# A change to a kernel

A Trainium2 kernel in raw Bass. Each change is traced through the code before it is run; then its result is given, and at the end why.

## The inputs

From the reference program:

~~~python
kernel_name = 'mk_prb_d4_jaxref_r4_b03d82'
~~~

The reference program's inputs, by name, type and shape:

~~~text
L0_attn_x: float32 [8, 512, 256]
L0_attn_time_decay: float32 [256]
L0_attn_time_first: float32 [256]
L0_attn_time_shift: float32 [1, 1, 256]
L0_attn_Wk: float32 [256, 256]
L0_attn_Wv: float32 [256, 256]
L0_attn_Wr: float32 [256, 256]
L0_attn_Wck: float32 [256, 1024]
L0_attn_Wcv: float32 [1024, 256]
L0_attn_Wcr: float32 [256, 256]
L0_attn_ln1_g: float32 [256]
L0_attn_ln1_b: float32 [256]
L0_attn_ln2_g: float32 [256]
L0_attn_ln2_b: float32 [256]
L0_ffn_input_ids: int32 [2, 128]
L0_ffn_gate_w: float32 [16, 256]
L0_ffn_gate_b: float32 [16]
L0_ffn_w13: float32 [16, 256, 256]
L0_ffn_w2: float32 [16, 256, 128]
L0_ffn_w13_s: float32 [256, 256]
L0_ffn_w2_s: float32 [256, 128]
L1_attn_Wq: float32 [256, 256]
L1_attn_Wk: float32 [256, 256]
L1_attn_Wv: float32 [256, 256]
L1_attn_Wo: float32 [256, 256]
L1_attn_gamma: float32 [16]
L1_attn_beta: float32 [16]
L1_ffn_weight: float32 [256, 256]
L1_ffn_alpha: float32 [1]
L1_ffn_bias: float32 [256]
L2_attn_W_qkvf: float32 [1024, 256]
L2_attn_W_conv: float32 [16, 16, 4]
L2_attn_W_proj: float32 [256, 256]
L2_attn_W_ff1: float32 [256, 1024]
L2_attn_W_ff2: float32 [1024, 256]
L2_attn_ln1_g: float32 [256]
L2_attn_ln1_b: float32 [256]
L2_attn_ln2_g: float32 [256]
L2_attn_ln2_b: float32 [256]
L2_ffn_router_w: float32 [8, 256]
L2_ffn_up_proj: float32 [8, 256, 512]
L2_ffn_down_proj: float32 [8, 256, 256]
L3_attn_W_qkv: float32 [256, 768]
L3_attn_b_qkv: float32 [768]
L3_attn_W_vconv: float32 [256, 3]
L3_ffn_gamma1: float32 [256]
L3_ffn_Wq: float32 [256, 256]
L3_ffn_bq: float32 [256]
L3_ffn_Wdown: float32 [256, 64]
L3_ffn_bdown: float32 [64]
L3_ffn_Wup: float32 [64, 512]
L3_ffn_bup: float32 [512]
L3_ffn_Wo: float32 [256, 256]
L3_ffn_bo: float32 [256]
L3_ffn_gamma2: float32 [256]
L3_ffn_Wg: float32 [256, 8]
L3_ffn_bg: float32 [8]
L3_ffn_We: float32 [8, 256, 256]
~~~

## The kernel

This version passes the check below. Parts that the changes do not touch are left out, as marked.

~~~python
from contextlib import ExitStack
import concourse.bass as bass
from concourse import mybir
F32 = mybir.dt.float32
ALU = mybir.AluOpType
ACT = mybir.ActivationFunctionType
AX = mybir.AxisListType
P = 128
B, T, D = 8, 512, 256
KD = D // P
TT = T // P
NT = B * TT
LN_EPS = 1e-5
ONE = 1
# ... lines 15 to 32 left out
    def sb(self, name, *shape):
        return self.stack.enter_context(self.nc.sbuf_tensor(f"{self.phase}_{name}", [P, *shape], F32))
    def ps(self, name, *shape):
        return self.stack.enter_context(self.nc.psum_tensor(f"{self.phase}_{name}", [P, *shape], F32))
# ... lines 37 to 39 left out
def wait_apart(engine, always, sem, value):
    value = ONE + value
    if not isinstance(value, int):
        value = engine.to_reg(value)
# ... lines 44 to 46 left out
    def __init__(self, nc, room, name, keep, eps=None):
# ... lines 48 to 81 left out
def layer0_project(nc, io, keep):
    with ExitStack() as stack:
        room = Room(nc, stack, "p0")
# ... lines 85 to 98 left out
        v_sb = room.sb("v_sb", KD, T)
        r_sb = room.sb("r_sb", KD, T)
        scores = room.sb("scores", TT, EXPERTS0)
# ... lines 102 to 111 left out
        ps_v = room.ps("ps_v", KD, T)
# ... lines 113 to 225 left out
        def _(act):
            act.wait_ge(cols_in, ONE + DMA)
            act.wait_ge(setup_done, ONE + 5)
            def rows_turned(i):
                act.wait_ge(hn_turned, ONE + i + 1)
                act.wait_ge(projected, ONE + 3 * i)
                for k in range(KD):
                    last = nc.scalar.activation(hT[:, k, 1:T + 1], ps_h[:, k, :], ACT.Identity,
                                                bias=cols[:, k, 1:2], scale=cols[:, k, 0:1])
                last.then_inc(hT_ready, 1)
                act.wait_ge(xn_turned, ONE + i + 1)
                act.wait_ge(up_done, ONE + i)
                nc.scalar.copy(xnT[:], ps_x[:]).then_inc(xnT_ready, 1)
# ... lines 239 to 270 left out
        def _(pe):
            pe.wait_ge(weights_in, ONE + 5 * DMA)
            pe.wait_ge(setup_done, ONE + 5)
            def turn_rows(i):
                pe.wait_ge(xn_ready, ONE + i + 1)
                pe.wait_ge(scores_ready, ONE + i)
                for k in range(KD):
                    for t in range(TT):
                        last = nc.tensor.transpose(ps_x[:, k, t * P:(t + 1) * P], xn[:, t, k * P:(k + 1) * P], ident[:])
                last.then_inc(xn_turned, 1)
                pe.wait_ge(hn_ready, ONE + i + 1)
                pe.wait_ge(r_out, ONE + i)
                for k in range(KD):
                    for t in range(TT):
                        last = nc.tensor.transpose(ps_h[:, k, t * P:(t + 1) * P], hn[:, t, k * P:(k + 1) * P], ident[:])
                last.then_inc(hn_turned, 1)
# ... lines 287 to 325 left out
def layer0_experts(nc, io, keep):
    UNIT_STEPS = T // (EXPERTS0 * B)
    with ExitStack() as stack:
        room = Room(nc, stack, "p1")
# ... lines 330 to 338 left out
        ps_y = [room.ps(f"ps_y{n}", TT, D) for n in range(2)]
# ... lines 340 to 358 left out
        def _(dve):
# ... lines 360 to 375 left out
            def combine(m, t, e, half=None):
                part = slice(0, D) if half is None else slice(half * D // 2, (half + 1) * D // 2)
# ... lines 378 to 422 left out
        def _(act):
            act.sem_inc(gu_free, 2)
            with act.Fori(0, EXPERTS0 // 2) as j:
                for m in range(2 * B):
# ... lines 427 to 430 left out
                    nc.scalar.copy(up_rows[m % 2][:], ps_gu[m % 2][:, 1, :]).then_inc(silu_ready, 1)
# ... lines 432 to 434 left out
        def _(pe):
# ... lines 436 to 451 left out
            def unit(j, m, with_next):
                if with_next:
                    after = m + 1
                    if after % B == 0:
                        pe.wait_ge(weights_in[after // B % 2], ONE + 2 * DMA * (j + 1 + after // (2 * B)))
# ... lines 457 to 466 left out
def layer0_mix(nc, io, keep):
    FF = 4 * D
    NF = FF // P
    with ExitStack() as stack:
        room = Room(nc, stack, "p2")
# ... lines 472 to 477 left out
        ones = room.sb("ones", 1)
        v_sb = room.sb("v_sb", KD, T)
# ... lines 480 to 510 left out
        def _(sp):
            def load_batch(i):
                sp.wait_ge(y_ready, ONE + i)
                sp.dma_start(v_sb[:], io.v_scratch[bass.ds(i, 1)].rearrange("a p k t -> p (a k) t")).then_inc(v_in, DMA)
# ... lines 515 to 519 left out
            for dst, src in ((w_ck[:], io.l0_w_ck), (w_cr[:], io.l0_w_cr), (w_cv[:], io.l0_w_cv)):
                sp.dma_start(dst, src).then_inc(weights_in, DMA)
# ... lines 522 to 537 left out
        def _(dve):
# ... lines 539 to 541 left out
            nc.vector.memset(ones[:], 1.0).then_inc(setup_done, 1)
            def values(i):
                dve.wait_ge(q_read, ONE + i + 1)
                dve.wait_ge(v_in, ONE + DMA * (i + 1))
                nc.vector.reciprocal(inv[:], inv[:]).then_inc(chain, 1)
                dve.wait_ge(chain, ONE + CHAIN * i + 1)
                for k in range(KD):
                    last = nc.vector.tensor_tensor(inv[:, k, :], inv[:, k, :], q_at(i, k, 1), ALU.mult)
                last.then_inc(chain, 1)
                nc.vector.reciprocal(den[:], den[:]).then_inc(chain, 1)
                dve.wait_ge(chain, ONE + CHAIN * i + 2)
                for k in range(KD):
                    last = nc.vector.tensor_tensor_scan(total[:, k, 1:T + 1], v_sb[:, k, :], inv[:, k, :], 0.0,
                                                        ALU.add, ALU.mult)
                last.then_inc(chain, 1)
                dve.wait_ge(chain, ONE + CHAIN * i + 4)
                dve.wait_ge(y_turned, ONE + i)
                for k in range(KD):
                    last = nc.vector.scalar_tensor_tensor(out=y[:, k, :], in0=v_sb[:, k, :], scalar=bonus[:, k:k + 1],
                                                          in1=total[:, k, 0:T], op0=ALU.mult, op1=ALU.add)
                last.then_inc(chain, 1)
                dve.wait_ge(chain, ONE + CHAIN * i + 5)
                nc.vector.tensor_tensor(y[:], y[:], den[:], ALU.mult).then_inc(chain, 1)
                dve.wait_ge(chain, ONE + CHAIN * i + 6)
                dve.wait_ge(r_in, ONE + DMA * (i + 1))
                nc.vector.tensor_tensor(y[:], y[:], r_sb[:], ALU.mult).then_inc(y_ready, 1)
# ... lines 568 to 602 left out
        def _(act):
            act.wait_ge(cols_in, ONE + DMA)
            nc.scalar.activation(bonus[:], cols[:, :, 3], ACT.Exp).then_inc(setup_done, 1)
            with act.Fori(0, B) as i:
                def square(n):
                    act.wait_ge(kk_relu, ONE + NF * i + n + 1)
                    nc.scalar.activation(kk[:, n, :], kk[:, n, :], ACT.Square).then_inc(kk_ready, 1)
# ... lines 610 to 668 left out
                mix(i, True)
            mix(B - 1, False)
HEADS, HD = 16, 16
# ... lines 672 to 677 stand in the diff
    for bank, tiles in enumerate(((0,), (1, 3), (2,))):
        wait_free(bank)
        for s in tiles:
            at = SCORE_AT[s] - 512 * bank
            last = nc.tensor.matmul(ps[:, bank, at:at + T - s * P], key[:, s * P:(s + 1) * P],
                                    query[:, s * P:T], start=True, stop=True)
        signal(last)
def values_sum(nc, ps, probs, v, h):
    j = h % GROUP
    for s in range(TT):
        last = nc.tensor.matmul(ps[SLOT * j:SLOT * (j + 1), s * P:T], v[:, s, h, :],
                                probs[:, SCORE_AT[s]:SCORE_AT[s] + T - s * P],
                                start=(s == 0), stop=(s == TT - 1))
    return last
def layer1(nc, io, keep):
    with ExitStack() as stack:
        room = Room(nc, stack, "a1")
        ident, x_res = keep.ident, keep.x_res
        w_qkv = room.sb("w_qkv", KD, 3 * D)
        w_o = room.sb("w_o", KD, D)
        weight = room.sb("weight", KD, D)
# ... lines 699 to 710 stand in the diff
        ternary = room.sb("ternary", 2, KD * D)
        xn = room.sb("xn", TT, D)
        xnT = room.sb("xnT", KD, T)
# ... lines 714 to 718 left out
        root = room.sb("root", TT * 2 * HEADS)
        rough = room.sb("rough", TT * 2 * HEADS)
# ... lines 721 to 737 stand in the diff
        xn_ready, xn_turned, xnT_ready = room.sem("xn_ready"), room.sem("xn_turned"), room.sem("xnT_ready")
        qk_done, v_done, v_ready = room.sem("qk_done"), room.sem("v_done"), room.sem("v_ready")
# ... lines 740 to 742 left out
        qk_ready, q_turned, k_turned = room.sem("qk_ready"), room.sem("q_turned"), room.sem("k_turned")
        qT_ready = room.sem("qT_ready")
        k0_ready, k1_ready = room.sem("k0_ready"), room.sem("k1_ready")
        scored, score_squared, masked = room.sem("scored"), room.sem("score_squared"), room.sem("masked")
        head_done, group_out = room.sem("head_done"), room.sem("group_out")
# ... lines 748 to 751 left out
        block = room.block()
        SETUP = 8
# ... lines 754 to 760 stand in the diff
                n += 1
            assert n == 7
        @block.gpsimd
        def _(pool):
            def add_bias(i):
                xb = x_res[:, bass.ds(TT * i, TT), :]
                pool.wait_ge(xn_ready, ONE + i + 1)
# ... lines 768 to 781 stand in the diff
            ln.pool_rstd(pool, 0)
            pool.wait_ge(weights_in, ONE + 7 * DMA)
            add_bias(0)
            with pool.Fori(0, B - 1) as i:
                heads(i, True)
            heads(B - 1, False)
        @block.vector
        def _(dve):
            nc.vector.memset(ones[:], 1.0).then_inc(setup, 1)
            nc.vector.memset(eps[:], HD * LN_EPS).then_inc(setup, 1)
            nc.vector.memset(v_sb[:], 0.0).then_inc(setup, 1)
            dve.wait_ge(setup, ONE + 3)
            nc.vector.memset(v_sb[:, :, :, HD:HD + 1], 1.0).then_inc(setup, 1)
# ... lines 795 to 800 left out
            def head_norms(i):
                for t in range(TT):
# ... lines 803 to 806 left out
                    if t == 0:
                        dve.wait_ge(q_turned, ONE + i)
                        dve.wait_ge(k_turned, ONE + i)
# ... lines 810 to 828 left out
                                               op0=ALU.add, op1=ALU.mult).then_inc(rstd_done, 1)
                dve.wait_ge(rstd_done, ONE + i + 1)
# ... lines 831 to 847 stand in the diff
                    nc.vector.tensor_scalar(den[:, t, :], sums_t[:, :, HD], LN_EPS, None, ALU.add).then_inc(den_step, 1)
                    dve.wait_ge(den_step, ONE + 2 * (TT * i + t) + 1)
                    nc.vector.reciprocal(den[:, t, :], den[:, t, :]).then_inc(den_step, 1)
                    dve.wait_ge(den_step, ONE + 2 * (TT * i + t) + 2)
                    nc.vector.tensor_tensor(y[:, t, :].rearrange("p (h c) -> p h c", c=HD), sums_t[:, :, 0:HD],
# ... lines 853 to 859 stand in the diff
                nc.vector.tensor_tensor(xb, xb, ps_y[:].rearrange("p a d -> p (a d)"), ALU.add).then_inc(x_added, 1)
# ... lines 861 to 872 stand in the diff
            nc.vector.tensor_scalar(ternary[:, 1, :], w_row, limit[:, 1:2], consts[:, 2:3], ALU.is_lt, ALU.mult).then_inc(limit_done, 1)
            dve.wait_ge(limit_done, ONE + 4)
# ... lines 875 to 881 stand in the diff
                finish(i, True)
            finish(B - 1, False)
        @block.scalar
        def _(act):
            act.wait_ge(weights_in, ONE + 7 * DMA)
            nc.scalar.activation(abs_w[:], weight[:].rearrange("p k d -> p (k d)"), ACT.Abs,
                                 accum_out=abs_sum[:]).then_inc(abs_done, 1)
            act.wait_ge(setup, ONE + SETUP)
            def rows_turned(i):
                act.wait_ge(xn_turned, ONE + i + 1)
                act.wait_ge(kept, ONE + i)
                nc.scalar.copy(xnT[:], ps_a[:]).then_inc(xnT_ready, 1)
            def square_centred(i):
                act.wait_ge(qk_centred, ONE + TT * (i + 1))
                act.wait_ge(spread_done, ONE + i)
                nc.scalar.activation(squares[:], centred[:], ACT.Square).then_inc(squared, 1)
            def spread_roots(i):
                act.wait_ge(spread_eps, ONE + i + 1)
                nc.scalar.activation(root[:], spread[:], ACT.Sqrt).then_inc(rooted, 1)
            def keep_rows(i):
# ... lines 902 to 956 stand in the diff
                heads(i, True)
                operands(i + 1, True)
            heads(B - 1, False)
# ... lines 960 to 969 stand in the diff
                    for t in range(TT):
                        last = nc.tensor.transpose(ps_a[:, k, t * P:(t + 1) * P], xn[:, t, k * P:(k + 1) * P], ident[:])
                last.then_inc(xn_turned, 1)
            def queries_keys(i, t):
                if t == 0:
                    pe.wait_ge(xnT_ready, ONE + i + 1)
                if t >= 2:
                    pe.wait_ge(qk_centred, ONE + TT * i + t - 1)
                for k in range(KD):
                    last = nc.tensor.matmul(ps_a[:, t % 2, :], xnT[:, k, t * P:(t + 1) * P], w_qkv[:, k, 0:2 * D],
                                            start=(k == 0), stop=(k == KD - 1))
                last.then_inc(qk_done, 1)
# ... lines 982 to 988 stand in the diff
                last.then_inc(v_done, 1)
# ... lines 990 to 996 stand in the diff
                pe.wait_ge(y_ready, ONE + TT * (i + 1))
                for k in range(KD):
                    for t in range(TT):
                        last = nc.tensor.transpose(ps_s[:, k, t * P:(t + 1) * P], y[:, t, k * P:(k + 1) * P], ident[:])
                last.then_inc(y_turned, 1)
                pe.wait_ge(kept, ONE + i + 1)
                out = ps_y[:].rearrange("p a (b d) -> p (a b) d", d=D)
# ... lines 1004 to 1012 left out
            def turn_keys(i):
                pe.wait_ge(qk_ready, ONE + i + 1)
                for k in range(KD):
                    for t in range(TT):
                        last = nc.tensor.transpose(ps_a[:, k, t * P:(t + 1) * P],
                                                   centred[:, t, D + k * P:D + (k + 1) * P], ident[:])
# ... lines 1019 to 1070 stand in the diff
                operands(i, True)
# ... lines 1072 to 1078 stand in the diff
FUTURE = 4
EXPERTS2 = 8
NEG = -1e30
QUERY_AT = (896, 1024, 512, 0)
BANK_TILES = ((3,), (2, 0), (1,))
def layer2_attend(nc, io, keep):
    with ExitStack() as stack:
        room = Room(nc, stack, "a2")
# ... lines 1087 to 1091 left out
        head_mask = room.sb("head_mask", PER_BLOCK)
# ... lines 1093 to 1098 left out
        qT = room.sb("qT", KD, T)
        kT = room.sb("kT", HEADS, T)
        q_tok = room.sb("q_tok", TT, D)
        v_sb = room.sb("v_sb", TT, HEADS, SLOT)
# ... lines 1103 to 1108 left out
        probs = [room.sb(f"probs{n}", SCORE_LEN) for n in range(2)]
        probsT = [room.sb(f"probsT{n}", SCORE_LEN) for n in range(2)]
        yT = room.sb("yT", HEADS // GROUP, T)
# ... lines 1112 to 1117 left out
        ps_a = room.ps("ps_a", 3, T)
        ps_s = room.ps("ps_s", 3, T)
        ps_y = room.ps("ps_y", 2, T)
# ... lines 1121 to 1123 left out
        setup, conv_zeroed = room.sem("setup"), room.sem("conv_zeroed")
# ... lines 1125 to 1128 left out
        k0_ready, k1_ready = room.sem("k0_ready"), room.sem("k1_ready")
# ... lines 1130 to 1135 left out
        scored, hidden_later = room.sem("scored"), room.sem("hidden_later")
# ... lines 1137 to 1139 left out
        head_done, group_out = room.sem("head_done"), room.sem("group_out")
# ... lines 1141 to 1148 left out
        G = HEADS // GROUP
# ... lines 1150 to 1153 left out
        def _(sp):
            for dst, src in ((cols[:], io.l2_cols), (head_mask[:], io.head_mask), (w_fqvk[:], io.l2_w_fqvk)):
                sp.dma_start(dst, src).then_inc(first_in, DMA)
            sp.dma_start(hide_later[:], io.hide_later).then_inc(later_in, DMA)
            sp.wait_ge(conv_zeroed, ONE + 1)
            for h in range(PER_BLOCK):
                rows = slice(h * HD, (h + 1) * HD)
                sp.dma_start(conv[rows, :, rows], io.l2_conv).then_inc(later_in, DMA)
# ... lines 1162 to 1193 left out
        def _(dve):
            nc.vector.memset(v_sb[:], 0.0).then_inc(setup, 1)
            dve.wait_ge(setup, ONE + 1)
            nc.vector.memset(v_sb[:, :, :, HD:HD + 1], 1.0).then_inc(setup, 1)
# ... lines 1198 to 1210 left out
            def prepare(i, before):
                dve.wait_ge(k_done, ONE + i + 1)
                dve.wait_ge(scored, ONE + 3 * HEADS * i)
                for h in range(PER_BLOCK, HEADS):
                    nc.vector.tensor_scalar(kT[:, h, :], ps_y[:, 1, :], head_mask[:, h - PER_BLOCK:h - PER_BLOCK + 1],
                                            None, ALU.mult).then_inc(k1_ready, 1)
# ... lines 1217 to 1247 left out
            def head_max(i, h):
                u = HEADS * i + h
                flat = ps_s[:].rearrange("p a c -> p (a c)")
                def hide(bank, at, blocks):
                    dve.wait_ge(scored, ONE + 3 * u + bank + 1)
                    there = flat[:, at:at + blocks * P].rearrange("p (a c) -> p a c", c=P)
                    nc.vector.tensor_tensor(there, there, hide_later[:].rearrange("p (a c) -> p a c", a=1)
                                            .broadcast_to([P, blocks, P]), ALU.add).then_inc(hidden_later, 1)
                def maxima(bank, tiles):
                    dve.wait_ge(hidden_later, ONE + 3 * u + bank + 1)
# ... lines 1258 to 1261 left out
                def negate(bank, tiles):
                    dve.wait_ge(maxed, ONE + 3 * u + bank + 1)
# ... lines 1264 to 1279 left out
            def head_copy(i, h):
                u = HEADS * i + h
                dve.wait_ge(turned, ONE + 3 * u + 2)
                if h >= 2:
                    dve.wait_ge(head_done, ONE + u - 1)
                nc.vector.tensor_copy(probsT[h % 2][:, 512:1024], ps_a[:, 1, :]).then_inc(odd_turned_out, 1)
# ... lines 1286 to 1299 left out
            def divide(i, t):
# ... lines 1301 to 1305 left out
                rows = y[:, t, :].rearrange("p (h c) -> p h c", c=HD)
# ... lines 1307 to 1312 left out
                nc.vector.tensor_tensor(rows, rows, den[:, t, :].rearrange("p (h a) -> p h a", a=1)
                                        .broadcast_to([P, HEADS, HD]), ALU.mult).then_inc(y_ready, 1)
# ... lines 1315 to 1319 left out
            def heads(i, after):
# ... lines 1321 to 1344 left out
        def _(act):
            act.wait_ge(first_in, ONE + FIRST)
            act.wait_ge(setup, ONE + 2)
# ... lines 1348 to 1359 left out
            def front(i, before):
                act.wait_ge(hn_turned, ONE + i + 1)
                for k in range(KD):
                    last = nc.scalar.activation(hT[:, k, :], ps_a[:, k, :], ACT.Identity, bias=cols[:, k, 1:2],
                                                scale=cols[:, k, 0:1])
# ... lines 1365 to 1383 left out
            def heads(i):
                def exponents(h):
                    u = HEADS * i + h
                    pr = probs[h % 2]
# ... lines 1388 to 1424 left out
        def _(pe):
# ... lines 1426 to 1454 left out
            def turn_back(i, t):
                if t >= 2:
                    pe.wait_ge(y_ready, ONE + TT * i + t - 1)
                for g in range(G):
                    last = nc.tensor.transpose(ps_y[:, t % 2, g * P:(g + 1) * P], yT[:, g, t * P:(t + 1) * P], ident[:])
                last.then_inc(y_back, 1)
            def turn_rows(i):
                pe.wait_ge(y_ready, ONE + TT * (i + 1))
                for k in range(KD):
                    for t in range(TT):
                        last = nc.tensor.transpose(ps_s[:, k, t * P:(t + 1) * P], y[:, t, k * P:(k + 1) * P], ident[:])
                last.then_inc(y_turned, 1)
# ... lines 1467 to 1514 left out
            def heads(i, before):
# ... lines 1516 to 1544 left out
                def attend(h):
                    u = HEADS * i + h
                    pe.wait_ge(turned_out, ONE + 2 * (u + 1))
                    pe.wait_ge(odd_turned_out, ONE + u + 1)
                    if h % GROUP == 0 and h >= 2 * GROUP:
                        pe.wait_ge(group_out, ONE + G * i + h // GROUP - 1)
                    values_sum(nc, ps_y[:, (h // GROUP) % 2, :], probsT[h % 2], v_sb, h).then_inc(head_done, 1)
# ... lines 1552 to 1573 left out
def layer2_mix(nc, io, keep):
    FF = 4 * D
    NF = FF // P
    with ExitStack() as stack:
        room = Room(nc, stack, "b2")
# ... lines 1579 to 1599 left out
        ps_a = room.ps("ps_a", 2, T)
        ps_gu = [room.ps(f"ps_gu{n}", 2, T) for n in range(2)]
        ps_y = room.ps("ps_y", TT, D)
# ... lines 1603 to 1717 left out
        def _(act):
            act.wait_ge(first_in, ONE + 2 * DMA)
            def columns(i):
# ... lines 1721 to 1723 left out
                for k in range(KD):
                    last = nc.scalar.activation(hT[:, k, :], ps_gu[0][:, k, :], ACT.Identity, bias=cols[:, k, 1:2],
                                                scale=cols[:, k, 0:1])
# ... lines 1727 to 1821 left out
def layer3_attend(nc, io, keep):
    with ExitStack() as stack:
        room = Room(nc, stack, "a3")
# ... lines 1825 to 1830 left out
        qT = room.sb("qT", KD, T)
        kT = room.sb("kT", KD, T)
# ... lines 1833 to 1843 left out
        probs = room.sb("probs", SCORE_LEN)
        probsT = room.sb("probsT", SCORE_LEN)
        summed = room.sb("summed", TT, D)
        ps_a = room.ps("ps_a", 3, T)
        ps_s = room.ps("ps_s", 3, T)
        ps_o = room.ps("ps_o", 2, T)
        ln = LayerNorm(nc, room, "ln", keep)
        weights_in, setup, xn_saved = room.sem("weights_in"), room.sem("setup"), room.sem("xn_saved")
        xn_ready, xn_turned, xnT_ready = room.sem("xn_ready"), room.sem("xn_turned"), room.sem("xnT_ready")
        q_done, k_done, v_done = room.sem("q_done"), room.sem("k_done"), room.sem("v_done")
# ... lines 1854 to 1857 left out
        scored, hidden_later, maxed, neg_max_ready = (room.sem("scored"), room.sem("hidden_later"),
                                                      room.sem("maxed"), room.sem("neg_max_ready"))
# ... lines 1860 to 1881 left out
        def _(dve):
# ... lines 1883 to 1907 left out
            def maxima(i):
                dve.wait_ge(scored, ONE + 3 * (i + 1))
                lead = flat[:, 384:384 + 3 * 384].rearrange("p (a c) -> p a c", c=384)[:, :, 0:P]
# ... lines 1911 to 2050 left out
def layer3_mix(nc, io, keep):
    with ExitStack() as stack:
        room = Room(nc, stack, "b3")
# ... lines 2054 to 2060 left out
        rows = room.sb("rows", 2 * D + EXPERTS3)
# ... lines 2062 to 2089 left out
        weights_in, setup, zeroed, xn_in = room.sem("weights_in"), room.sem("setup"), room.sem("zeroed"), room.sem("xn_in")
# ... lines 2091 to 2178 left out
        def _(dve):
# ... lines 2180 to 2190 left out
            def heads(i, before, after):
# ... lines 2192 to 2243 left out
                nc.vector.tensor_tensor(yr, yr, att_inv[:].rearrange("p (h a) -> p h a", a=1)
                                        .broadcast_to([P, TT * HEADS, HD]), ALU.mult).then_inc(y_ready, 1)
# ... lines 2246 to 2303 left out
        def _(act):
            act.wait_ge(weights_in, ONE + NLOAD * DMA)
            act.wait_ge(setup, ONE + 1)
# ... lines 2307 to 2320 left out
            def first(i):
                turned_out(i, 0, h1_turned, h1T_ready)
                act.wait_ge(down_done, ONE + i + 1)
                nc.scalar.activation(downT[:], ps_kv[0][:], ACT.Identity, bias=b_down[:, 0:1]).then_inc(downT_ready, 1)
                for t in range(TT):
                    act.wait_ge(kv_done, ONE + TT * i + t + 1)
                    if isinstance(i, int) and i == 0:
                        nc.scalar.copy(kv[:, t, :], ps_kv[(t + 1) % 2][:]).then_inc(kv_ready, 1)
                        continue
                    act.wait_ge(av_multiplied, ONE + TT * (i - 1) + t + 1)
                    nc.scalar.copy(kv[:, t, :], ps_kv[(t + 1) % 2][:]).then_inc(kv_ready, 1)
# ... lines 2332 to 2335 left out
            def exp_half(i, half):
                act.wait_ge(soft_step, ONE + 6 * i + 2 * half + 2)
                nc.scalar.activation(att[:, 2 * half:2 * half + 2, :], att[:, 2 * half:2 * half + 2, :], ACT.Exp,
                                     scale=HD ** -0.5).then_inc(exped, 1)
            def heads(i, before, after):
# ... lines 2341 to 2349 left out
                nc.scalar.copy(ynT[:], ps_t[:]).then_inc(ynT_ready, 1)
# ... lines 2351 to 2360 left out
        def _(pe):
# ... lines 2362 to 2389 left out
            def heads(i, before, after):
# ... lines 2391 to 2399 left out
                pe.wait_ge(q_ready, ONE + i + (2 if after else 1))
# ... lines 2401 to 2437 left out
        room = Room(nc, stack, "all")
# ... lines 2439 to 2459 left out
        room = Room(nc, stack, "constants")
# ... lines 2461 to 2478 left out
        room = Room(nc, stack, "out")
# ... lines 2480 to 2486 left out
def kernel(**a):
# ... lines 2488 to 2492 left out
    f4 = np.float32
    def k_major(w):
        return np.ascontiguousarray(w.reshape(-1, P, w.shape[-1]).transpose(1, 0, 2))
# ... lines 2496 to 2500 left out
    data = {
        "x": x,
        "ident": np.eye(P, dtype=f4),
        "l0_w_kvr": k_major(np.concatenate([a["L0_attn_Wk"], a["L0_attn_Wv"], a["L0_attn_Wr"]], 1)),
        "l0_w_gate": k_major(a["L0_ffn_gate_w"].T),
        "l0_gate_b": all_rows(a["L0_ffn_gate_b"]),
        "l0_w13s": k_major(a["L0_ffn_w13_s"].T),
        "l0_w2s": a["L0_ffn_w2_s"].T,
        "l0_cols": columns(a["L0_attn_ln1_g"], a["L0_attn_ln1_b"], a["L0_attn_time_shift"].reshape(D), a["L0_attn_time_decay"]),
        "l0_w13": a["L0_ffn_w13"].transpose(0, 2, 1).reshape(EXPERTS0, KD, P, 2 * INTER0).transpose(0, 2, 1, 3),
        "l0_w2": a["L0_ffn_w2"].transpose(0, 2, 1),
        "l0_w_ck": k_major(a["L0_attn_Wck"]),
        "l0_w_cv": k_major(a["L0_attn_Wcv"]),
        "l0_w_cr": k_major(a["L0_attn_Wcr"]),
# ... lines 2515 to 2525 stand in the diff
                               np.repeat(a["L1_ffn_alpha"], P)], -1),
    })
    w_q, w_k, w_v, w_f = np.split(a["L2_attn_W_qkvf"], 4, 0)
    data.update({
        "hide_later": np.triu(np.full((P, P), NEG, f4), 1),
        "l2_w_fqvk": k_major(np.concatenate([w_f, w_q, w_v, w_k], 0).T),
        "l2_w_proj": k_major(a["L2_attn_W_proj"].T),
        "l2_conv": a["L2_attn_W_conv"].transpose(0, 2, 1),
        "l2_cols": columns(a["L2_attn_ln1_g"], a["L2_attn_ln1_b"]),
        "l2_w_router": k_major(a["L2_ffn_router_w"].T),
        "l2_w_up": a["L2_ffn_up_proj"].reshape(EXPERTS2, KD, P, 2 * D).transpose(2, 0, 1, 3),
        "l2_w_down": a["L2_ffn_down_proj"].reshape(EXPERTS2, KD, P, D).transpose(2, 0, 1, 3),
# ... lines 2538 to 2562 left out
    io = namedtuple("Dram", dram)(**dram)
# ... lines 2564 to 2566 left out
~~~

## The check

Each version is built for the chip and then run in the instruction-level simulator with its race detector on. The run must end, and the outputs must be finite and agree with the reference within bounds. A version can fail by a data race, a semaphore race, a deadlock, NaN or inf, wrong values, a read of memory that it has not written, or a refusal by the build. The simulator fills memory that was never written with NaN and refuses most reads of bytes that still belong to an earlier tile. The race detector takes semaphore waits and drains, with what follows from them, as order. Queue order serves between TensorE's matmuls and transposes, except in the row-tile case below; on another engine it does not order a compute instruction's write after an earlier compute instruction's read, whatever the distance. It also counts as data races, when nothing orders them, two engines on one PSUM bank and 32-partition quadrant, reads included; two matmuls from different row tiles of one tiling mode into one bank and quadrant; and two Pool instructions in which different Q7 cores both read or both write the same 16 partitions, the cores being counted from each operand's start partition. A wait on an engine's compute instruction covers its earlier compute instructions. Most reads of SBUF or PSUM bytes last written under another tensor's name are refused, padding included.

## Change 1, to the kernel above

~~~diff
--- before.py
+++ after.py
@@ -672,6 +672,8 @@
 PER_BLOCK = P // HD
 SLOT = 32
 GROUP = P // SLOT
+GROUPS = HEADS // GROUP
+PARTS = 3 * GROUP
 SCORE_AT = (0, 512, 1024, 896)
 SCORE_LEN = T + 3 * P + 2 * P + P
 def causal_scores(nc, ps, key, query, wait_free, signal):
@@ -699,12 +701,12 @@
         w_eff = room.sb("w_eff", KD, D)
         bias = room.sb("bias", D)
         consts = room.sb("consts", 3)
-        head_mask = room.sb("head_mask", PER_BLOCK)
+        half_mask = room.sb("half_mask", 2)
         causal = room.sb("causal", P)
         ones = room.sb("ones", P)
         eps = room.sb("eps", TT * 2 * HEADS)
-        gain = room.sb("gain", 1 + PER_BLOCK)
-        shift = room.sb("shift", 1 + PER_BLOCK)
+        gain = room.sb("gain", 3)
+        shift = room.sb("shift", 3)
         abs_w = room.sb("abs_w", KD * D)
         abs_sum = room.sb("abs_sum", 1)
         limit = room.sb("limit", 2)
@@ -721,17 +723,16 @@
         minus_half_error = room.sb("minus_half_error", 2, TT * 2 * HEADS)
         rstd = room.sb("rstd", TT * 2 * HEADS)
         qT = room.sb("qT", KD, T)
-        kT = room.sb("kT", HEADS, T)
+        kT = room.sb("kT", GROUPS, T)
         v_sb = room.sb("v_sb", TT, HEADS, SLOT)
-        probs = [room.sb(f"probs{n}", SCORE_LEN) for n in range(2)]
-        yT = room.sb("yT", HEADS // GROUP, T)
+        probs = [room.sb(f"probs{n}", GROUP, SCORE_LEN) for n in range(2)]
+        yT = room.sb("yT", GROUPS, T)
         den = room.sb("den", TT, HEADS)
         y = room.sb("y", TT, D)
         ynT = room.sb("ynT", KD, T)
         ps_a = room.ps("ps_a", 2, T)
-        ps_s = room.ps("ps_s", 3, T)
+        ps_s = room.ps("ps_s", GROUP, T)
         ps_y = room.ps("ps_y", 2, T)
-        ps_v = room.ps("ps_v", 1, T)
         ln = LayerNorm(nc, room, "ln", keep)
         weights_in, setup = room.sem("weights_in"), room.sem("setup")
         abs_done, abs_summed, limit_done = room.sem("abs_done"), room.sem("abs_summed"), room.sem("limit_done")
@@ -754,7 +755,7 @@
         @block.sync
         def _(sp):
             n = 0
-            for dst, src in ((weight[:], io.l1_weight), (consts[:], io.l1_consts), (head_mask[:], io.head_mask),
+            for dst, src in ((weight[:], io.l1_weight), (consts[:], io.l1_consts), (half_mask[:], io.half_mask),
                              (bias[:], io.l1_bias), (causal[:], io.causal), (w_qkv[:], io.l1_w_qkv),
                              (w_o[:], io.l1_w_o)):
                 sp.dma_start(dst, src).then_inc(weights_in, DMA)
@@ -768,14 +769,19 @@
                 nc.gpsimd.tensor_tensor(xb, xb, bias[:].rearrange("p (a d) -> p a d", a=1).broadcast_to([P, TT, D]),
                                         ALU.add).then_inc(bias_added, 1)
             def heads(i, after):
-                for h in range(HEADS):
-                    pool.wait_ge(score_squared, ONE + 3 * (HEADS * i + h + 1))
-                    pr = probs[h % 2]
-                    lead = pr[:, 0:SCORE_LEN].rearrange("p (a c) -> p a c", c=256)[:, 0:5:2, 0:P]
-                    nc.gpsimd.tensor_tensor(lead, lead, causal[:].rearrange("p (a c) -> p a c", a=1).broadcast_to([P, 3, P]),
-                                            ALU.mult)
-                    nc.gpsimd.tensor_tensor(pr[:, 896:1024], pr[:, 896:1024], causal[:], ALU.mult).then_inc(masked, 1)
-                    if after and h == 0:
+                for g in range(GROUPS):
+                    pr = probs[g % 2]
+                    for part in range(3):
+                        pool.wait_ge(score_squared, ONE + PARTS * (GROUPS * i + g) + GROUP * (part + 1))
+                        if part == 1:
+                            lead = pr[:, :, T:SCORE_LEN].rearrange("p j (a c) -> p j a c", c=3 * P)[:, :, :, 0:P]
+                            allowed = causal[:].rearrange("p (j a c) -> p j a c", j=1, a=1).broadcast_to([P, GROUP, 2, P])
+                        else:
+                            at = SCORE_AT[part]
+                            lead = pr[:, :, at:at + P]
+                            allowed = causal[:].rearrange("p (j c) -> p j c", j=1).broadcast_to([P, GROUP, P])
+                        nc.gpsimd.tensor_tensor(lead, lead, allowed, ALU.mult).then_inc(masked, 1)
+                    if after and g == 0:
                         ln.pool_rstd(pool, i + 1)
                 if after:
                     add_bias(i + 1)
@@ -831,17 +837,13 @@
                 rows = centred[:].rearrange("p t (h c) -> p (t h) c", c=HD)
                 nc.vector.tensor_tensor(rows, rows, rstd[:].rearrange("p (h a) -> p h a", a=1)
                                         .broadcast_to([P, TT * 2 * HEADS, HD]), ALU.mult).then_inc(qk_ready, 1)
-            def late_keys(i, heads):
-                if heads[0] == PER_BLOCK:
-                    dve.wait_ge(k_turned, ONE + i + 1)
-                    dve.wait_ge(scored, ONE + 3 * HEADS * i)
-                for h in heads:
-                    m = 1 + h - PER_BLOCK
-                    nc.vector.tensor_scalar(kT[:, h, :], ps_a[:, 1, :], gain[:, m:m + 1], shift[:, m:m + 1],
+            def late_keys(i):
+                dve.wait_ge(k_turned, ONE + i + 1)
+                dve.wait_ge(scored, ONE + PARTS * GROUPS * i)
+                for m in range(2):
+                    nc.vector.tensor_scalar(kT[:, 2 + m, :], ps_a[:, 1, :], gain[:, 1 + m:2 + m], shift[:, 1 + m:2 + m],
                                             ALU.mult, ALU.add).then_inc(k1_ready, 1)
             def finish(i, after):
-                if after:
-                    late_keys(i + 1, range(PER_BLOCK, PER_BLOCK + 3))
                 for t in range(TT):
                     dve.wait_ge(y_back, ONE + TT * i + t + 1)
                     sums_t = ps_y[:, t % 2, :].rearrange("p (h c) -> p h c", c=SLOT)
@@ -853,7 +855,7 @@
                                             den[:, t, :].rearrange("p (h a) -> p h a", a=1).broadcast_to([P, HEADS, HD]),
                                             ALU.mult).then_inc(y_ready, 1)
                 if after:
-                    late_keys(i + 1, range(PER_BLOCK + 3, HEADS))
+                    late_keys(i + 1)
                 dve.wait_ge(out_done, ONE + i + 1)
                 dve.wait_ge(bias_added, ONE + i + 1)
                 xb = x_res[:, bass.ds(TT * i, TT), :].rearrange("p a d -> p (a d)")
@@ -861,12 +863,12 @@
             norms(0)
             dve.wait_ge(weights_in, ONE + 7 * DMA)
             nc.vector.tensor_scalar(gain[:, 0:1], consts[:, 0:1], HD ** 0.5, None, ALU.mult).then_inc(setup, 1)
-            nc.vector.tensor_scalar(gain[:, 1:], head_mask[:], consts[:, 0:1], HD ** 0.5, ALU.mult, ALU.mult).then_inc(setup, 1)
+            nc.vector.tensor_scalar(gain[:, 1:], half_mask[:], consts[:, 0:1], HD ** 0.5, ALU.mult, ALU.mult).then_inc(setup, 1)
             nc.vector.tensor_copy(shift[:, 0:1], consts[:, 1:2]).then_inc(setup, 1)
-            nc.vector.tensor_scalar(shift[:, 1:], head_mask[:], consts[:, 1:2], None, ALU.mult).then_inc(setup, 1)
+            nc.vector.tensor_scalar(shift[:, 1:], half_mask[:], consts[:, 1:2], None, ALU.mult).then_inc(setup, 1)
             dve.wait_ge(abs_summed, ONE + 1)
-            nc.vector.tensor_scalar(limit[:, 0:1], ps_v[:, 0, 0:1], 0.7 / (D * D), None, ALU.mult).then_inc(limit_done, 1)
-            nc.vector.tensor_scalar(limit[:, 1:2], ps_v[:, 0, 0:1], -0.7 / (D * D), None, ALU.mult).then_inc(limit_done, 1)
+            nc.vector.tensor_scalar(limit[:, 0:1], ps_s[:, 3, 0:1], 0.7 / (D * D), None, ALU.mult).then_inc(limit_done, 1)
+            nc.vector.tensor_scalar(limit[:, 1:2], ps_s[:, 3, 0:1], -0.7 / (D * D), None, ALU.mult).then_inc(limit_done, 1)
             dve.wait_ge(limit_done, ONE + 2)
             w_row = weight[:].rearrange("p k d -> p (k d)")
             nc.vector.tensor_scalar(ternary[:, 0, :], w_row, limit[:, 0:1], consts[:, 2:3], ALU.is_gt, ALU.mult).then_inc(limit_done, 1)
@@ -875,7 +877,7 @@
             nc.vector.tensor_tensor(w_eff[:].rearrange("p k d -> p (k d)"), ternary[:, 0, :], ternary[:, 1, :],
                                     ALU.subtract).then_inc(limit_done, 1)
             head_norms(0)
-            late_keys(0, range(PER_BLOCK, HEADS))
+            late_keys(0)
             with dve.Fori(0, B - 1) as i:
                 norms(i + 1)
                 head_norms(i + 1)
@@ -902,55 +904,49 @@
                 act.wait_ge(out_done, ONE + i)
                 act.wait_ge(xnT_ready, ONE + i + 1)
                 nc.scalar.copy(xnT_kept[:], xnT[:]).then_inc(kept, 1)
+            def values(i):
+                for t in range(TT):
+                    act.wait_ge(v_done, ONE + TT * i + t + 1)
+                    nc.scalar.copy(v_sb[:, t, :, 0:HD],
+                                   ps_s[:, 2 + t % 2, 0:D].rearrange("p (h c) -> p h c", c=HD)).then_inc(v_ready, 1)
             def operands(i, before):
                 act.wait_ge(q_turned, ONE + i + 1)
                 nc.scalar.activation(qT[:], ps_s[:, 0:2, :], ACT.Identity, bias=shift[:, 0:1], scale=gain[:, 0:1]).then_inc(qT_ready, 1)
                 act.wait_ge(k_turned, ONE + i + 1)
-                def key(h):
-                    nc.scalar.activation(kT[:, h, :], ps_a[:, 0, :], ACT.Identity, bias=shift[:, 1 + h:2 + h],
-                                         scale=gain[:, 1 + h:2 + h]).then_inc(k0_ready, 1)
-                def value(t):
-                    act.wait_ge(v_done, ONE + TT * i + t + 1)
-                    ps = ps_v[:, 0, 0:D] if t % 2 else ps_s[:, 2, 0:D]
-                    nc.scalar.copy(v_sb[:, t, :, 0:HD], ps.rearrange("p (h c) -> p h c", c=HD)).then_inc(v_ready, 1)
-                for keys, t in (((0, 1), 0), ((), 1), ((2,), 2), ((), 3)):
-                    for h in keys:
-                        key(h)
-                    value(t)
-                key(3)
+                for m in range(2):
+                    nc.scalar.activation(kT[:, m, :], ps_a[:, 0, :], ACT.Identity, bias=shift[:, 1 + m:2 + m],
+                                         scale=gain[:, 1 + m:2 + m]).then_inc(k0_ready, 1)
                 if before:
                     output_rows(i - 1)
-                for h in range(4, PER_BLOCK):
-                    key(h)
             def output_rows(i):
                 act.wait_ge(y_turned, ONE + i + 1)
                 nc.scalar.copy(ynT[:], ps_s[:, 0:2, :]).then_inc(ynT_ready, 1)
+            def group_rows(i, g):
+                act.wait_ge(head_done, ONE + GROUPS * i + g + 1)
+                nc.scalar.copy(yT[:, g, :], ps_y[:, g % 2, :]).then_inc(group_out, 1)
             def heads(i, after):
-                for h in range(HEADS):
-                    if h >= 2:
-                        act.wait_ge(head_done, ONE + HEADS * i + h - 1)
-                    pr = probs[h % 2]
-                    for bank, width in enumerate((T, T, 2 * P)):
-                        act.wait_ge(scored, ONE + 3 * (HEADS * i + h) + bank + 1)
-                        nc.scalar.activation(pr[:, 512 * bank:512 * bank + width], ps_s[:, bank, 0:width],
-                                             ACT.Square, scale=HD ** -0.5).then_inc(score_squared, 1)
-                    if h % GROUP == 0 and h:
-                        act.wait_ge(head_done, ONE + HEADS * i + h)
-                        g = h // GROUP - 1
-                        nc.scalar.copy(yT[:, g, :], ps_y[:, g % 2, :]).then_inc(group_out, 1)
-                    if h == 1:
+                for g in range(GROUPS):
+                    if g >= 2:
+                        act.wait_ge(head_done, ONE + GROUPS * i + g - 1)
+                    for part, width in enumerate((T, T, 2 * P)):
+                        for j in range(GROUP):
+                            act.wait_ge(scored, ONE + PARTS * (GROUPS * i + g) + GROUP * part + j + 1)
+                            nc.scalar.activation(probs[g % 2][:, j, T * part:T * part + width], ps_s[:, j, 0:width],
+                                                 ACT.Square, scale=HD ** -0.5).then_inc(score_squared, 1)
+                    if g:
+                        group_rows(i, g - 1)
+                    if g == 0:
                         keep_rows(i)
-                    if after and h == 3:
-                        rows_turned(i + 1)
-                    if after and h == 9:
-                        square_centred(i + 1)
-                    if after and h == 11:
-                        spread_roots(i + 1)
-                act.wait_ge(head_done, ONE + HEADS * (i + 1))
-                g = HEADS // GROUP - 1
-                nc.scalar.copy(yT[:, g, :], ps_y[:, g % 2, :]).then_inc(group_out, 1)
+                        if after:
+                            rows_turned(i + 1)
+                group_rows(i, GROUPS - 1)
+                if after:
+                    square_centred(i + 1)
+                    values(i + 1)
+                    spread_roots(i + 1)
             rows_turned(0)
             square_centred(0)
+            values(0)
             spread_roots(0)
             operands(0, False)
             with act.Fori(0, B - 1) as i:
@@ -960,10 +956,9 @@
             output_rows(B - 1)
         @block.tensor
         def _(pe):
-            G = HEADS // GROUP
             pe.wait_ge(abs_done, ONE + 1)
             pe.wait_ge(setup, ONE + SETUP)
-            nc.tensor.matmul(ps_v[:, 0, 0:1], ones[:], abs_sum[:], start=True, stop=True).then_inc(abs_summed, 1)
+            nc.tensor.matmul(ps_s[:, 3, 0:1], ones[:], abs_sum[:], start=True, stop=True).then_inc(abs_summed, 1)
             def turn_rows(i):
                 pe.wait_ge(xn_ready, ONE + i + 1)
                 for k in range(KD):
@@ -982,7 +977,7 @@
             def values(i, t):
                 if t >= 2:
                     pe.wait_ge(v_ready, ONE + TT * i + t - 1)
-                ps = ps_v[:, 0, 0:D] if t % 2 else ps_s[:, 2, 0:D]
+                ps = ps_s[:, 2 + t % 2, 0:D]
                 for k in range(KD):
                     last = nc.tensor.matmul(ps, xnT[:, k, t * P:(t + 1) * P], w_qkv[:, k, 2 * D:3 * D],
                                             start=(k == 0), stop=(k == KD - 1))
@@ -990,7 +985,7 @@
             def turn_back(i, t):
                 if t >= 2:
                     pe.wait_ge(y_ready, ONE + TT * i + t - 1)
-                for g in range(G):
+                for g in range(GROUPS):
                     last = nc.tensor.transpose(ps_y[:, t % 2, g * P:(g + 1) * P], yT[:, g, t * P:(t + 1) * P], ident[:])
                 last.then_inc(y_back, 1)
             def output(i):
@@ -1019,52 +1014,67 @@
                 last.then_inc(k_turned, 1)
             def operands(i, before):
                 pe.wait_ge(limit_done, ONE + 5)
-                pe.wait_ge(score_squared, ONE + 3 * HEADS * i)
+                pe.wait_ge(score_squared, ONE + PARTS * GROUPS * i)
+                if before:
+                    pe.wait_ge(group_out, ONE + GROUPS * i)
+                for t in range(TT):
+                    values(i, t)
+                if before:
+                    for t in range(TT):
+                        turn_back(i - 1, t)
+                turn_keys(i)
                 for k in range(KD):
                     for t in range(TT):
                         last = nc.tensor.transpose(ps_s[:, k, t * P:(t + 1) * P], centred[:, t, k * P:(k + 1) * P], ident[:])
                 last.then_inc(q_turned, 1)
-                if before:
-                    pe.wait_ge(group_out, ONE + G * i)
-                for t in range(TT):
-                    if before:
-                        turn_back(i - 1, t)
-                    values(i, t)
                 pe.wait_ge(qT_ready, ONE + i + 1)
                 if before:
                     output(i - 1)
                 pe.wait_ge(v_ready, ONE + TT * (i + 1))
             def heads(i, before, after):
-                def attend(h):
-                    pe.wait_ge(masked, ONE + HEADS * i + h + 1)
-                    if h % GROUP == 0 and h >= 2 * GROUP:
-                        pe.wait_ge(group_out, ONE + G * i + h // GROUP - 1)
-                    values_sum(nc, ps_y[:, (h // GROUP) % 2, :], probs[h % 2], v_sb, h).then_inc(head_done, 1)
-                for h in range(HEADS):
-                    if h < PER_BLOCK:
-                        pe.wait_ge(k0_ready, ONE + PER_BLOCK * i + h + 1)
-                    else:
-                        pe.wait_ge(k1_ready, ONE + PER_BLOCK * i + h - PER_BLOCK + 1)
-                    causal_scores(nc, ps_s, kT[:, h, :], qT[:, h // PER_BLOCK, :],
-                                  lambda bank: pe.wait_ge(score_squared, ONE + 3 * (HEADS * i + h - 1) + bank + 1) if h else None,
-                                  lambda last: last.then_inc(scored, 1))
-                    if h == 1 and before:
+                def scores(g):
+                    b = g // 2
+                    if g == 0:
+                        pe.wait_ge(k0_ready, ONE + 2 * (i + 1))
+                    if g == 2:
+                        pe.wait_ge(k1_ready, ONE + 2 * (i + 1))
+                    for part, tiles in enumerate(((0,), (1, 3), (2,))):
+                        for j in range(GROUP):
+                            rows = slice(SLOT * j, SLOT * (j + 1))
+                            if g or part:
+                                pe.wait_ge(score_squared, ONE + PARTS * (GROUPS * i + g) + GROUP * (part - 1) + j + 1)
+                            for s in tiles:
+                                at = SCORE_AT[s] - T * part
+                                last = nc.tensor.matmul(ps_s[:, j, at:at + T - s * P], kT[rows, g, s * P:(s + 1) * P],
+                                                        qT[rows, b, s * P:T], start=True, stop=True)
+                            last.then_inc(scored, 1)
+                def attend(g):
+                    if g >= 2:
+                        pe.wait_ge(group_out, ONE + GROUPS * i + g - 1)
+                    for n, s in enumerate((0, 1, 3, 2)):
+                        pe.wait_ge(masked, ONE + 3 * (GROUPS * i + g) + (1, 2, 2, 3)[n])
+                        for j in range(GROUP):
+                            last = nc.tensor.matmul(ps_y[SLOT * j:SLOT * (j + 1), g % 2, s * P:T], v_sb[:, s, GROUP * g + j, :],
+                                                    probs[g % 2][:, j, SCORE_AT[s]:SCORE_AT[s] + T - s * P],
+                                                    start=(n == 0), stop=(n == TT - 1))
+                    last.then_inc(head_done, 1)
+                for g in range(GROUPS):
+                    scores(g)
+                    if g == 0 and after:
+                        pe.wait_ge(k0_ready, ONE + 2 * (i + 1))
+                        pe.wait_ge(k1_ready, ONE + 2 * (i + 1))
+                        turn_rows(i + 1)
+                    if g == 1 and before:
                         pe.wait_ge(x_added, ONE + i)
-                    if h:
-                        attend(h - 1)
-                    if after and h == 3:
-                        pe.wait_ge(k0_ready, ONE + PER_BLOCK * (i + 1))
-                        pe.wait_ge(k1_ready, ONE + PER_BLOCK * (i + 1))
-                        turn_rows(i + 1)
-                    if after and 5 <= h < 5 + TT:
-                        queries_keys(i + 1, h - 5)
-                if after:
-                    turn_keys(i + 1)
-                attend(HEADS - 1)
+                    if g:
+                        attend(g - 1)
+                    if after and g in (1, 2):
+                        for t in (2 * g - 2, 2 * g - 1):
+                            queries_keys(i + 1, t)
+                attend(GROUPS - 1)
             turn_rows(0)
             for t in range(TT):
                 queries_keys(0, t)
-            turn_keys(0)
             operands(0, False)
             heads(0, False, True)
             with pe.Fori(1, B - 1) as i:
@@ -1072,7 +1082,7 @@
                 heads(i, True, True)
             operands(B - 1, True)
             heads(B - 1, True, False)
-            pe.wait_ge(group_out, ONE + G * B)
+            pe.wait_ge(group_out, ONE + GROUPS * B)
             for t in range(TT):
                 turn_back(B - 1, t)
             output(B - 1)
@@ -2515,11 +2525,13 @@
         "l0_cols2": columns(a["L0_attn_ln2_g"], a["L0_attn_ln2_b"], a["L0_attn_time_shift"].reshape(D), a["L0_attn_time_first"]),
     }
     by_head = np.arange(P) // HD
+    in_groups = np.arange(D).reshape(2, GROUP, 2, HD).transpose(0, 2, 1, 3).reshape(D)
     data.update({
+        "half_mask": (by_head[:, None] % 2 == np.arange(2)[None, :]).astype(f4),
         "head_mask": (by_head[:, None] == np.arange(PER_BLOCK)[None, :]).astype(f4),
         "causal": np.triu(np.ones((P, P), f4)),
-        "l1_w_qkv": k_major(np.concatenate([a["L1_attn_Wq"], a["L1_attn_Wk"], a["L1_attn_Wv"]], 0).T),
-        "l1_w_o": k_major(a["L1_attn_Wo"].T),
+        "l1_w_qkv": k_major(np.concatenate([a["L1_attn_Wq"], a["L1_attn_Wk"], a["L1_attn_Wv"][in_groups]], 0).T),
+        "l1_w_o": k_major(a["L1_attn_Wo"].T[in_groups]),
         "l1_weight": k_major(a["L1_ffn_weight"].T),
         "l1_bias": all_rows(a["L1_ffn_bias"]),
         "l1_consts": np.stack([np.tile(a["L1_attn_gamma"], P // HD), np.tile(a["L1_attn_beta"], P // HD),
~~~

### Trace

1. The hunks, in order.
- Constants: `GROUPS` = 16//4 = 4, `PARTS` = 12.
- Tiles: `half_mask` (2) replaces `head_mask`; `gain` and `shift` have 3 columns; `kT` [4,512]; `probs` two of [4,1280]; `ps_s` 4 banks; `ps_v` removed.
- Sync: loads `io.half_mask`.
- Pool: masks per group in three parts, `masked` +3 per group.
- Vector: `late_keys` makes kT slots 2 and 3; the limit reads `ps_s[:, 3, 0:1]`.
- Scalar: `values` moved out of `operands`; squares per (part, j); `group_rows`.
- Tensor: values go to ps_s banks 2 and 3; `turn_keys` moves into `operands`; scores are row-tiled (K=32); `attend` is interleaved over j.
- Host: `in_groups` permutes Wv's rows and Wo.T's rows; `half_mask` is added.

2. Space. PSUM is 2+4+2 = 8 banks, as 2+3+2+1 was. SBUF: kT shrinks by 24 KiB and probs grows from 10 to 40 KiB. The printed tiles of the phase come to roughly 130 KiB, with x_res 32 KiB more, below the trn2 partition. Closed.

3. Does each v slot meet its head? Partition 32j+16p+c of block b is head 8b+2j+p. `half_mask` column m keeps parity m, and kT slot g = 2b+m. Score group g, tile j is therefore head 8b+2j+m; gain and shift are both masked, so the other 16 rows of the tile contribute 0. `in_groups` reshapes to (b, j, p, c) and transposes to (b, p, j, c), so slot (2b+p)*4+j = 4g+j, which is `v_sb[:, s, GROUP * g + j, :]`. y comes out in that order, and `a["L1_attn_Wo"].T[in_groups]` permutes the matching input rows. Values agree.

4. Regions of probs. Part 1 holds s=1 at 512..896 and s=3 at 896..1024. The mask view 512:1280 with c=384 starts at 512 and 896, each 128 wide: both diagonal blocks. Part 0 masks 0:128; part 2 masks 1024:1152. Three free dims (4, 2, 128) besides the partition fit the three-dim tensor_tensor form. All Pool operands start at partition 0, so the Q7 cores keep their own partitions.

5. Are the row tiles legal? Tile j reads kT and qT rows 32j..32j+31 and writes bank j only. The Trainium skill's PSUM page says different row tiles may not touch one bank at the same time; here each has its own bank, and s=1 and s=3 of one j share both tile and bank. Starts 0, 32, 64 and 96 are allowed positions. No conflict.

6. Do the four open groups of `attend` clear each other? j writes partitions 32j..32j+31 of bank g%2. The PSUM page gives the zero region as bank × written quadrants, so groups in different quadrants are independent. The order is 0, 1, 3, 2; s=0 has start and covers columns 0:512, and the rest add on subranges. Closed.

7. Counts of scores. ACT waits scored ≥ 1+12u+4·part+j+1. PE, before (g, part, j), waits score_squared ≥ 1+12u+4(part−1)+j+1. At u=0, part 1, j=0: 2, the first square, of bank 0. At u=1, part 0, j=3: 1+12−4+4 = 13, the last square of u=0. At u=31, part 2, j=3: 1+372+4+4 = 381, part 1 j=3 of the last group. Pool waits 12u+4(part+1), so all four j are squared. `attend` waits masked 3u+1, 2, 2, 3, matching s=0, 1, 3, 2.

8. Reuse of ps_s when g=0, part=0 has no wait. Banks 2 and 3 last held values; `v_ready` ≥ 1+4(i+1) ends `operands`. Banks 0 and 1 held q, closed by `qT_ready`; then output's transposes, whose reader is the ynT copy. The wait inside `output` stands in left-out lines 1004 to 1012, which the change does not touch; w_o's product needs ynT. Going into `operands`, score_squared ≥ 48i covers every square. The abs sum in bank 3 is read by both limit ops before limit_done reaches 5, which PE awaits.

9. Reuse of probs, v_sb, kT, qT. For g≥2 ACT waits head_done 4i+g−1, i.e. attend(g−2); g=0 and 1 follow `group_rows(i-1, 3)`. PE's attend waited masked, so Pool is ordered too. v_sb for i+1 is written after head_done 4(i+1). kT and qT are rewritten after scored 48i, which DVE awaits explicitly and ACT met in its last square. xnT is overwritten by `rows_turned(i+1)` after kept i+1, and the values matmuls reading it ended with v_done, awaited by ACT. Ordered.

10. ps_y and ps_a. attend(0) follows `x_added` ≥ i, so DVE's read of output is over; attend(2) waits group_out 4i+1, attend(3) 4i+2. turn_rows(i+1) waits k0_ready and k1_ready, both 2(i+1). queries_keys(i+1, 0) waits xnT_ready. turn_keys waits qk_ready, after DVE has centred all four tiles.

11. Can the moved work make a cycle? Start: PE's values(0) wait only limit_done, which DVE gives before head_norms(0); ACT runs square, values, roots; DVE then reaches qk_ready; PE turn_keys; DVE late_keys(0). Middle: PE heads(i) g=0 waits xn_ready for i+1, needing Pool's rstd after the three masks of g=0, whose scores are already issued, and DVE's norms, after finish(i−1), whose out_done came in operands(i). ACT copies xnT, and queries_keys waits only for DVE's centring. ACT group_rows(g−1) waits attend(g−1), issued after scores(g), whose squares ACT has done. After heads(i): PE values(i+1) need ACT values, after square_centred, after queries_keys; DVE gets its roots, reaches finish(i), and turn_back precedes turn_keys, so late_keys(i+1), placed after the last y_ready, is fed. output(i) needs ynT, which ACT copies after both kT slots. Last trip: group_out 4B, then turn_back, and finish(B−1) has no late_keys. No cycle.

12. Setup counts. setup still gets 4+4 = 8; sync still issues seven loads. `gain[:, 1:]` has 2 columns, as does `half_mask`. The Dram fields are built from `dram`, which is filled in left-out lines; head_mask remains for layer 2.

13. Weighing. The riskiest new access is the scores' row-tiled writes over ps_s banks that values, q and output used just before; `v_ready` ≥ 1+4(i+1), `qT_ready`, the wait inside `output` and the squared counts close it, one bank per row tile. No printed line leads to a failure, so the forecast is that the check is passed.

Verdict before the run: it passes the check (chance of passing: 85 in 100).

### Result

The version passed the check. It also gave the right result on a Trainium2 chip.

## Why change 1 passed

A near version deadlocked:

~~~text
DeadlockException: Deadlock detected!
simulate(): machine quiescent with 21 timeline(s) still parked — deadlock:
  core 0 I-5391: parked on SemWait { wait: SyncWait { sync_type: semaphore, id: 203, ant_name: Some("a1_score_squared"), wait_mode: sem_ge_reg, wait_value: None, wait_reg: Some("Pool_tmp_5388") }, receive_overhead_ns: 35 }
  core 0 I-5652: parked on SemWait { wait: SyncWait { sync_type: semaphore, id: 215, ant_name: Some("a1_rooted"), wait_mode: sem_ge_reg, wait_value: None, wait_reg: Some("DVE_tmp_5608") }, receive_overhead_ns: 7 }
[cut]
~~~

From that version to this one:

~~~diff
--- before.py
+++ after.py
@@ -1020,5 +1020,6 @@
                 for t in range(TT):
                     values(i, t)
-                    if before:
+                if before:
+                    for t in range(TT):
                         turn_back(i - 1, t)
                 turn_keys(i)
~~~

The place that could most easily have closed a cycle is `operands(i, before)` on the tensor queue. DVE runs `head_norms(i)` before `finish(i - 1)`, so `y_ready` for block i-1 comes only after the roots of block i. ACT runs `spread_roots(i)` after its whole `values(i)`, whose last copy needs the fourth `v_done`.

In the passing version all four `values(i, t)` are issued before any `turn_back(i - 1, t)`. ACT can then finish its copies and signal `rooted`; DVE goes on to `finish(i - 1)` and gives `y_ready`.

In the near version the two calls alternated. At i = 1, `turn_back(0, 2)` waits for `y_ready` ≥ `ONE` + 1 while `values(1, 3)` stands behind it. ACT lacks the fourth `v_done` and never reaches `spread_roots(1)`, DVE stays on `rooted`, and `finish(0)` never signals.

I-5652 on `a1_rooted` is DVE's link. I-5391, Pool on `a1_score_squared`, is likely a mask of a later group whose scores PE never issued. The PE and ACT waits are cut from the message, so those links are likely.

The rule comes from the code's queue order and waits: a wait must not stand ahead of an instruction that it depends on through other engines. The near version on a chip: not run.

The trace in hindsight. Step 11 decided it: it ran the chain from PE values through ACT roots to DVE's `finish` and back to `turn_back`. It did not say that all four values must precede `turn_back(i - 1, 2)`, and step 13 ranked the `ps_s` banks as riskier.

Step 2 is false: "printed tiles of the phase come to roughly 130 KiB"; those printed add up to about 107 KiB, others being left out. Step 11 is false in "queries_keys waits only for DVE's centring": t = 0 waits `xnT_ready`, t = 1 has no wait of its own, and t = 2 and 3 wait `qk_centred`. It is also false in "PE's values(0) wait only limit_done": the third and fourth of them also wait `v_ready`, for ACT's first and second copies.

Step 8 rested on the left-out wait inside `output`, step 12 on the left-out Dram fields. The build and run settle space and the fields, and show no race there in simulation; the chip run gave the right result.

To carry over. When work is moved within in-order queues, as the values were here, follow each wait through the other engines and check that what it needs is not issued behind it on its own queue, above all where two blocks' calls share one loop.
